# A change to a kernel

A Trainium2 kernel in Tile. Each change is traced through the code before it is run; then its result is given, and at the end why.

## The inputs

The reference program's inputs, by name, type and shape:

~~~text
x: float32 [2, 128, 256]
ctx_1024: float32 [2, 2048, 128]
mask_BxS2_bf1: bool [2, 2048]
L0_xattn_Wq: float32 [256, 2048]
L0_xattn_Wk: float32 [128, 1024]
L0_xattn_Wv: float32 [128, 1024]
L0_xattn_Wo: float32 [2048, 256]
L0_attn_W_in: float32 [256, 512]
L0_attn_conv_w: float32 [256, 256, 4]
L0_attn_conv_b: float32 [256]
L0_attn_W_x: float32 [256, 160]
L0_attn_W_dt: float32 [128, 256]
L0_attn_b_dt: float32 [256]
L0_attn_A_log: float32 [256, 16]
L0_attn_D: float32 [256]
L0_attn_W_out: float32 [256, 256]
L0_ffn_w1: float32 [1024, 256]
L0_ffn_w2: float32 [256, 1024]
L1_xattn_Wq: float32 [256, 256]
L1_xattn_bq: float32 [256]
L1_xattn_Wk: float32 [128, 256]
L1_xattn_bk: float32 [256]
L1_xattn_Wv: float32 [128, 256]
L1_xattn_bv: float32 [256]
L1_xattn_Wkv_dca: float32 [128, 512]
L1_xattn_bkv_dca: float32 [512]
L1_xattn_qn_w: float32 [16]
L1_xattn_qn_b: float32 [16]
L1_xattn_kn_w: float32 [16]
L1_xattn_kn_b: float32 [16]
L1_xattn_kn_dca_w: float32 [16]
L1_xattn_kn_dca_b: float32 [16]
L1_xattn_Wo: float32 [256, 256]
L1_xattn_bo: float32 [256]
L1_attn_qkv: float32 [256, 768]
L1_attn_o_proj: float32 [256, 256]
L1_attn_gamma: float32 [256]
L1_attn_beta: float32 [256]
L1_ffn_gate_W_packed: int32 [2048, 128]
L1_ffn_gate_scales: float32 [2048, 8]
L1_ffn_up_W_packed: int32 [2048, 128]
L1_ffn_up_scales: float32 [2048, 8]
L1_ffn_down_W_packed: int32 [256, 1024]
L1_ffn_down_scales: float32 [256, 64]
L2_xattn_Wq: float32 [256, 2048]
L2_xattn_Wk: float32 [128, 1024]
L2_xattn_Wv: float32 [128, 1024]
L2_xattn_Wo: float32 [2048, 256]
L2_attn_q_w: float32 [256, 256]
L2_attn_q_b: float32 [256]
L2_attn_k_w: float32 [256, 256]
L2_attn_k_b: float32 [256]
L2_attn_v_w: float32 [256, 256]
L2_attn_v_b: float32 [256]
L2_attn_o_w: float32 [256, 256]
L2_attn_o_b: float32 [256]
L2_attn_q_norm_gamma: float32 [16]
L2_attn_q_norm_beta: float32 [16]
L2_attn_k_norm_gamma: float32 [16]
L2_attn_k_norm_beta: float32 [16]
L2_ffn_norm_w: float32 [256]
L2_ffn_router_w: float32 [32, 256]
L2_ffn_w1: float32 [32, 256, 256]
L2_ffn_w2: float32 [32, 128, 256]
L2_ffn_sg: float32 [256, 256]
L2_ffn_su: float32 [256, 256]
L2_ffn_sd: float32 [256, 256]
L3_xattn_Wq: float32 [256, 2048]
L3_xattn_Wk: float32 [128, 1024]
L3_xattn_Wv: float32 [128, 1024]
L3_xattn_Wo: float32 [2048, 256]
L3_attn_in_proj_w: float32 [1288, 256]
L3_attn_out_proj_w: float32 [256, 512]
L3_attn_D: float32 [8]
L3_attn_dt_bias: float32 [8]
L3_attn_A_log: float32 [8]
L3_attn_bnorm_w: float32 [128]
L3_attn_cnorm_w: float32 [128]
L3_attn_ln_w: float32 [256]
L3_attn_ln_b: float32 [256]
L3_ffn_gate_w: float32 [8, 256]
L3_ffn_w13: float32 [8, 512, 256]
L3_ffn_w2: float32 [8, 256, 256]
L3_ffn_sw1: float32 [256, 256]
L3_ffn_sw2: float32 [256, 256]
L3_ffn_sw3: float32 [256, 256]
L3_ffn_expert_bias: float32 [8]
~~~

## The kernel

This version passes the check below. Parts that the changes do not touch are left out, as marked.

~~~python
import math
from contextlib import ExitStack
import numpy as np
import concourse.bass as bass
import concourse.tile as tile
from concourse import mybir
from concourse.masks import make_identity
F32 = mybir.dt.float32
F16 = mybir.dt.float16
BF16 = mybir.dt.bfloat16
I32 = mybir.dt.int32
U8 = mybir.dt.uint8
FP8 = mybir.dt.float8e4
AF = mybir.ActivationFunctionType
ALU = mybir.AluOpType
AX = mybir.AxisListType
P = 128
B = 2
T = 128
D = 256
S = 2048
NCH = 16
NEG = -1e30
RND = 1.5 * 2.0**23
SIZE = {F32: 4, I32: 4, mybir.dt.uint32: 4, F16: 2, BF16: 2, U8: 1}
SLOTS = ((64, 48), (512, 8), (1024, 14), (2048, 10), (4096, 13))
NE, NP = 4, 8
PACE = {}
def bc(ap, axis, n):
    ap = ap.unsqueeze(axis)
    shape = list(ap.shape)
    shape[axis] = n
    return ap.to_broadcast(shape)
class Net:
    def __init__(self, tc, ctx, I):
        self.tc, self.nc, self.I = tc, tc.nc, I
        nc = self.nc
        self.c = ctx.enter_context(tc.tile_pool(name="cst", bufs=1))
        self.s = ctx.enter_context(tc.tile_pool(name="wrk", bufs=1))
        self.pp = ctx.enter_context(tc.tile_pool(name="psm", bufs=1, space=bass.MemoryType.PSUM))
        self.dr = ctx.enter_context(tc.tile_pool(name="drm", bufs=1, space=bass.MemoryType.DRAM))
        self.n = 0
        self.cx, self.kv, self.streams, self.done, self.busy = {}, {}, {}, set(), False
        self.idf = self.const("idf", [P, P], F32)
        make_identity(nc, self.idf)
# ... lines 46 to 51 left out
        nc.gpsimd.memset(self.ones, 1.0)
        self.b14 = self.const("b14", [P, 1], F32)
        nc.gpsimd.memset(self.b14, 10.0 * math.log(2.0))
        self.oneb = self.const("oneb", [P, P], BF16)
        nc.gpsimd.memset(self.oneb, 1.0)
        self.iota = self.const("iota", [P, 32], F32)
        nc.gpsimd.iota(self.iota, [[1, 32]], base=0, channel_multiplier=0, allow_small_or_imprecise_dtypes=True)
# ... lines 59 to 74 left out
    def name(self, s):
        self.n += 1
        return f"{s}_{self.n}"
    def const(self, tag, shape, dt):
        return self.c.tile(shape, dt, tag=tag, name=tag)
    def t(self, tag, shape, dt=F32, bufs=1):
        n = SIZE[dt]
        for k in shape[1:]:
            n *= k
        size, num = next((s, k) for s, k in SLOTS if n <= s)
        return self.s.tile([P] + list(shape[1:]), dt, tag=f"s{size}", name=self.name(tag), bufs=num)[: shape[0]]
    def x_tile(self, b):
        return self.c.tile([P, D], F32, tag=f"x{b}", name=self.name("x"), bufs=2)
    def ps(self, shape=(P, 512), dt=F32):
        tag, k = (("xs", 3), ("bg", 2))[self.th[2]]
        return self.pp.tile(list(shape), dt, tag=tag, name=self.name(tag), bufs=k)
    def acc(self, shape):
        tag = ("xav", "bav")[self.th[2]]
        return self.pp.tile(list(shape), F32, tag=tag, name=self.name(tag), bufs=1)
    def mm(self, out, lhsT, rhs, start, stop):
        self.nc.tensor.matmul(out, lhsT, rhs, start=start, stop=stop)
    def mm3(self, out, lh, ll, rh, rl, start, stop):
        self.mm(out, lh, rh, start, False)
        self.mm(out, lh, rl, False, False)
        self.mm(out, ll, rh, False, stop)
    def tr(self, out, in_):
        n = in_.shape[0]
        self.nc.tensor.transpose(out, in_, self.ident[in_.dtype][:n, :n])
    def split(self, src, hi, lo, scale=None, hi_eng="act", lo_eng="dve"):
        nc = self.nc
        if hi_eng == "act":
            if scale is None:
                nc.scalar.copy(hi, src)
            else:
                nc.scalar.mul(hi, src, scale)
        elif scale is None:
            nc.vector.tensor_copy(hi, src)
        else:
            nc.vector.tensor_scalar(hi, src, scale, None, ALU.mult)
        if scale is not None:
            nc.vector.scalar_tensor_tensor(lo, src, scale, hi, ALU.mult, ALU.subtract)
        elif lo_eng == "pool":
            nc.gpsimd.tensor_tensor(lo, src, hi, ALU.subtract)
        else:
            nc.vector.tensor_tensor(lo, src, hi, ALU.subtract)
    def load(self, tag, name, shape, dt=F32, bufs=1, src=None):
        t = self.t(tag, shape, dt, bufs)
        self.nc.sync.dma_start(t, self.I[name] if src is None else src)
        return t
    def rstd(self, out, var, eps, scale=1.0, tag="rs"):
        nc = self.nc
        n, p = var.shape[-1], var.shape[0]
        h = self.t(f"{tag}h{n}", [P, n], bufs=2)[:p]
        t = self.t(f"{tag}t{n}", [P, n], bufs=2)[:p]
        r = self.t(f"{tag}r{n}", [P, n], bufs=2)[:p]
        nc.vector.tensor_scalar(h, var, 0.5 * scale, 0.5 * eps, ALU.mult, ALU.add)
        ti, ri = t.bitcast(I32), r.bitcast(I32)
        nc.vector.tensor_scalar(ti, h.bitcast(I32), 1, None, ALU.arith_shift_right)
        nc.vector.tensor_scalar(ri, ti, -1.0, float(0x5F3759DF - (1 << 22) - (1 << 31)), ALU.mult, ALU.add)
        for k in range(3):
            if n == 1:
                nc.vector.scalar_tensor_tensor(t, r, h, r, ALU.mult, ALU.mult)
            else:
                nc.vector.tensor_tensor(t, r, r, ALU.mult)
                nc.vector.tensor_tensor(t, t, h, ALU.mult)
            nc.vector.scalar_tensor_tensor(out if k == 2 else r, t, 1.5, r, ALU.subtract, ALU.mult)
    def ln(self, out, x, b, eps=1e-5):
        nc = self.nc
        st = self.t("lnst", [P, 6])
        mv = self.t("lnmv", [P, 2])
        r = self.t("lnr", [P, 1])
        nc.vector.bn_stats(st, x)
        nc.vector.bn_aggr(mv, st)
        self.rstd(r, mv[:, 1:2], eps)
        nc.vector.tensor_scalar(out, x, mv[:, 0:1], r, ALU.subtract, ALU.mult)
    def xnorm(self, x, b):
        xn = self.t("xn", [P, D], bufs=2)
        self.ln(xn, x, b)
        return xn
    def transT(self, src, b, n=2):
        ps = self.ps([P, n, T])
        for k in range(n):
            self.tr(ps[:, k], src[:, k * P : (k + 1) * P])
        return ps
    def xT32(self, xn, b):
        ps = self.transT(xn, b)
        o = self.t("xT", [P, 2, T], bufs=2)
        self.nc.scalar.copy(o, ps)
        return o
    def xT16(self, xn, b):
        ps = self.transT(xn, b)
        h = self.t("xTh", [P, 2, T], F16, bufs=2)
        l = self.t("xTl", [P, 2, T], F16, bufs=2)
        self.split(ps, h, l)
        return h, l
    def prep_ctx(self, b):
        nc = self.nc
        idx = self.t("idx", [P, NCH])
        nc.gpsimd.iota(idx, [[1, NCH]], base=0, channel_multiplier=NCH, allow_small_or_imprecise_dtypes=True)
        I = self.I
        m8 = self.load("m8", "", [P, NCH], U8, src=I["maskN"][b])
        cn = [self.load("cn", "", [P, 8, P], src=I["ctxN"][b][:, 8 * k : 8 * k + 8]) for k in range(2)]
        hs = [slice(1024 * k, 1024 * k + 1024) for k in range(2)]
        mr = [self.load("mr", "", [P, 1024], U8, src=I["maskR"][b : b + 1, h].to_broadcast([P, 1024])) for h in hs]
        cT = [self.load("cT", "", [P, 1024], src=I["ctxT"][b][:, h]) for h in hs]
        mf = self.t("mf", [P, NCH])
        nc.vector.tensor_copy(mf, m8)
        key = self.t("key", [P, NCH])
        nc.vector.memset(key, 1e6)
        nc.vector.copy_predicated(key, m8, idx)
        mn = self.t("mn", [P, 1])
        nc.vector.tensor_reduce(mn, key, AX.X, ALU.min)
        ps = self.ps()
        self.tr(ps[:1, :P], mn)
        m1 = self.t("m1", [1, 1])
        nc.vector.tensor_reduce(m1, ps[:1, :P], AX.X, ALU.min)
        self.mm(ps[:, 256:257], self.ones[:1, :], m1, True, True)
        oh = self.t("oh", [P, NCH])
        nc.vector.tensor_scalar(oh, idx, ps[:, 256:257], None, ALU.is_equal)
        pr = self.ps()
        for j in range(NCH):
            self.mm(pr[:, 0:1], cn[j // 8][:, j % 8], oh[:, j : j + 1], j == 0, j == NCH - 1)
        row = self.t("row", [P, 1])
        nc.vector.tensor_copy(row, pr[:, 0:1])
        h = self.const(f"cTh{b}", [P, S], F16)
        l = self.const(f"cTl{b}", [P, S], F16)
        ah = self.const(f"cah{b}", [P, NCH, P + 1], F16)
        al = self.const(f"cal{b}", [P, NCH, P], F16)
        for k in range(2):
            cs = self.t("cs", [P, 1024])
            nc.vector.tensor_copy(cs, row.to_broadcast([P, 1024]))
            nc.vector.copy_predicated(cs, mr[k], cT[k])
            self.split(cs, h[:, hs[k]], l[:, hs[k]], lo_eng="pool")
        yield 8
        for k in range(2):
            js = slice(8 * k, 8 * k + 8)
            nc.vector.tensor_tensor(cn[k], cn[k], bc(mf[:, js], 2, P), ALU.mult)
            self.split(cn[k], ah[:, js, :P], al[:, js], lo_eng="pool")
        nc.vector.tensor_copy(ah[:, :, P], mf)
        self.cx[b] = h, l, ah, al
        self.done.add(f"ctx{b}")
        yield 4
    def wait(self, key):
        while key not in self.done:
            yield 1
    def xattn(self, b, x, L):
        nc = self.nc
        cTh, cTl, cah, cal = self.cx[b]
        I = self.I
        xT = self.xT32(self.xnorm(x, b), b)
        sc = 1.0 / math.sqrt(128.0)
        st = [dict() for _ in range(8)]
        xg = lambda sh: self.pp.tile(sh, F32, tag="xg", name=self.name("xg"), bufs=1)
        xt = lambda tag, sh, dt=F32, k=1: self.s.tile(sh, dt, tag=tag, name=self.name(tag), bufs=k)
        ya = xt("xya", [P, D], F32, 2)
        def wload(g):
            s = st[g]
            s["wq"] = xt("xwq", [P, 2, D], F32, 2)
            nc.sync.dma_start(s["wq"], I[f"{L}_Wq"][:, :, g * D : (g + 1) * D])
            s["wk"] = xt("xwk", [P, P], F32, 2)
            nc.sync.dma_start(s["wk"], I[f"{L}_WkT"][:, g])
        def wload2(g):
            s = st[g]
            s["wv"] = xt("xwv", [P, P], F32, 2)
            nc.sync.dma_start(s["wv"], I[f"{L}_Wv"][:, g])
            s["wo"] = xt("xwo", [P, 2, D], F32, 2)
            nc.sync.dma_start(s["wo"], I[f"{L}_Wo"][:, 2 * g : 2 * g + 2])
        def qproj(g):
            s = st[g]
            wq = s.pop("wq")
            pq = xg([P, 2, T])
            for i in range(2):
                for c in range(2):
                    self.mm(pq[:, i], wq[:, c, i * P : (i + 1) * P], xT[:, c], c == 0, c == 1)
            q = xt("xq", [P, 2 * T], F32, 2)
            nc.scalar.copy(q, pq.rearrange("p a t -> p (a t)"))
            s["q32"] = q
        def qk(g):
            s = st[g]
            pq = xg([P, 2 * T])
            self.mm(pq, s.pop("wk"), s.pop("q32"), True, True)
            qh = xt("xqh", [P, 2 * T], F16, 3)
            ql = xt("xql", [P, 2 * T], F16, 3)
            self.split(pq, qh, ql)
            s["q"] = qh, ql
        def maxes(g, k):
            s = st[g]
            if k == 0:
                s["mx"] = xt("xmx", [P, 2, 4], F32, 2)
            for i in range(2):
                pt = self.ps()
                self.mm(pt, s["q"][0][:, i * T : (i + 1) * T], cTh[:, 512 * k : 512 * k + 512], True, True)
                nc.vector.tensor_reduce(s["mx"][:, i, k : k + 1], pt, AX.X, ALU.max)
        def mrow(g):
            m = xt("xm", [P, 2], F32, 2)
            nc.vector.tensor_reduce(m, st[g].pop("mx"), AX.X, ALU.max, negate=True)
            hl = xt("xmh", [P, 2, 2], BF16, 2)
            nc.vector.tensor_copy(hl[:, :, 0], m)
            nc.vector.tensor_tensor(hl[:, :, 1], m, hl[:, :, 0], ALU.subtract)
            pm = self.pp.tile([P, 2, T], BF16, tag="xg", name=self.name("xg"), bufs=1)
            for i in range(2):
                self.tr(pm[:2, i], hl[:, i])
            row = xt("xrow", [P, 2, T], BF16, 2)
            nc.vector.tensor_copy(row[:2], pm[:2])
            st[g]["row"] = row[:2].rearrange("p a t -> p (a t)")
            st[g]["P"] = []
        def expo(g, pc):
            qh, ql = st[g]["q"]
            ex = xt("xE", [P, 4, 2 * T], F32, NE)
            for a in range(2):
                pt = self.ps([P, 2, 2 * T])
                for k in range(2):
                    j = 4 * pc + 2 * a + k
                    self.mm(pt[:, k], self.oneb[:2], st[g]["row"], True, False)
                    self.mm3(pt[:, k], cTh[:, j * P : (j + 1) * P], cTl[:, j * P : (j + 1) * P], qh, ql, False, True)
                nc.scalar.activation(ex[:, 2 * a : 2 * a + 2], pt, AF.Exp, bias=self.b14, scale=sc)
            hl = xt("xP", [P, 2, 4, 2 * T], F16, NP)
            ph, pl = hl[:, 0], hl[:, 1]
            self.split(ex, ph, pl, hi_eng="act" if pc % 2 else "dve", lo_eng="pool")
            st[g]["P"].append((ph, pl))
        def av(g, k):
            Pp = st[g]["P"]
            if k == 0:
                st[g]["pa"] = self.pp.tile([P, 2, P + 1], F32, tag="xav", name=self.name("xav"), bufs=1)
            pa = st[g]["pa"]
            i = k // 2
            for j in range(8 * (k % 2), 8 * (k % 2) + 8):
                ph, pl = (z[:, j % 4, i * T : (i + 1) * T] for z in Pp[j // 4])
                self.mm(pa[:, i], ph, cah[:, j], j == 0, False)
                self.mm(pa[:, i, :P], ph, cal[:, j], False, False)
                self.mm(pa[:, i], pl, cah[:, j], False, j == NCH - 1)
            if k < 3:
                return
            rs = xt("xrs", [P, 2, 1], F32, 2)
            nc.vector.tensor_scalar(rs, pa[:, :, P : P + 1], 1e-30, None, ALU.max)
            nc.vector.reciprocal(rs, rs)
            o = xt("xo", [P, 2, P], F32, 1)
            for i in range(2):
                nc.vector.tensor_scalar(o[:, i], pa[:, i, :P], rs[:, i], None, ALU.mult)
            st[g] = {"o": o, "wv": st[g].get("wv"), "wo": st[g].get("wo")}
        def otr(g):
            o = st[g].pop("o")
            po = xg([P, 2, T])
            for i in range(2):
                self.tr(po[:, i], o[:, i])
            oc = xt("xoc", [P, 2 * T], F32, 1)
            nc.scalar.copy(oc, po.rearrange("p a t -> p (a t)"))
            st[g]["oc"] = oc
        def vproj(g):
            pv = xg([P, 2, T])
            self.mm(pv.rearrange("p a t -> p (a t)"), st[g].pop("wv"), st[g].pop("oc"), True, True)
            OT = xt("xOT", [P, 2, T], F32, 1)
            nc.scalar.copy(OT, pv)
            st[g]["OT"] = OT
        def oproj(g):
            OT, wo = st[g].pop("OT"), st[g].pop("wo")
            py = xg([P, D])
            for i in range(2):
                self.mm(py, OT[:, i], wo[:, i], i == 0, i == 1)
            out = self.x_tile(b) if g == 7 else ya
            nc.vector.tensor_tensor(out, py, ya if g else x, ALU.add)
            return out
        ok = lambda g: 0 <= g < 8
        for g in range(2):
            wload(g)
            qproj(g)
            qk(g)
        for k in range(4):
            maxes(0, k)
        yield 8
        for tau in range(40):
            g, k = divmod(tau, 4)
            if k == 0:
                if ok(g + 2):
                    wload(g + 2)
                if ok(g - 1):
                    wload2(g - 1)
                if ok(g):
                    mrow(g)
            if ok(g):
                expo(g, k)
            if k == 0 and ok(g + 2):
                qproj(g + 2)
            if k == 2 and ok(g + 2):
                qk(g + 2)
            if ok(g + 1):
                maxes(g + 1, k)
            e = tau - 5
            if ok(e // 4):
                av(e // 4, e % 4)
            if ok(g - 2):
                if k == 1:
                    otr(g - 2)
                elif k == 2:
                    vproj(g - 2)
                elif k == 3:
                    xo = oproj(g - 2)
            if tau == 28:
                self.busy = False
                self.done.add("first")
            yield 3.9
        yield 2
        return xo
    def softplus(self, out, z, tag):
        nc = self.nc
        sh = list(z.shape)
        e, s, s2, p = (self.t(f"{tag}{k}", sh) for k in range(4))
        nc.vector.scalar_tensor_tensor(e, z, -1.0, z, ALU.mult, ALU.max)
        nc.scalar.activation(e, e, AF.Exp, scale=-1.0)
        nc.vector.tensor_scalar(s, e, 2.0, None, ALU.add)
        nc.vector.reciprocal(s, s)
        nc.vector.tensor_tensor(s, s, e, ALU.mult)
        nc.vector.tensor_tensor(s2, s, s, ALU.mult)
        nc.vector.tensor_scalar(p, s2, 1.0 / 13, None, ALU.mult)
        for k in (11, 9, 7, 5, 3):
            nc.vector.scalar_tensor_tensor(p, p, 1.0 / k, s2, ALU.add, ALU.mult)
        nc.vector.scalar_tensor_tensor(p, p, 1.0, s, ALU.add, ALU.mult)
        nc.vector.tensor_scalar(e, z, 0.0, None, ALU.max)
        nc.vector.scalar_tensor_tensor(out, p, 2.0, e, ALU.mult, ALU.add)
    def mamba(self, b, x):
        nc = self.nc
        t = lambda tag, sh, dt=F32: self.t(f"ma_{tag}", sh, dt)
        I = self.I
        vec = self.load("ma_vec", "L0a_vec", [P, 2, 19])
# ... lines 399 to 404 left out
        A = t("A", [P, 2, 16])
        nc.vector.tensor_scalar(A, vec[:, :, 3:], 88.7, None, ALU.min)
        nc.scalar.activation(A, A, AF.Exp)
        dm = t("dm", [P, 2, 16])
        nc.vector.reciprocal(dm, A)
        nc.vector.tensor_scalar(dm, dm, 200.0, None, ALU.mult)
        nc.vector.tensor_scalar(A, A, -1.0, None, ALU.mult)
        sel = t("sel", [64, 32], F16)
        nc.vector.tensor_tensor(sel, self.idf[:64, :32], self.idf[:64, 32:64], ALU.add)
        xn = self.xnorm(x, b)
        xT = self.xT32(xn, b)
        yield 5
        ps = self.ps([P, 4, T])
        for n in range(4):
            for c in range(2):
                self.mm(ps[:, n], Win[:, c, n * P : (n + 1) * P], xT[:, c], c == 0, c == 1)
        xcp = t("xcp", [P, 2, T + 3])
        nc.vector.memset(xcp[:, :, 0:3], 0.0)
        nc.scalar.copy(xcp[:, :, 3:], ps[:, 0:2])
        sr = t("sr", [P, 2, T])
        th = t("th", [P, 2, T])
        nc.scalar.activation(th, ps[:, 2:4], AF.Tanh, scale=0.5)
        nc.vector.scalar_tensor_tensor(sr, th, 1.0, ps[:, 2:4], ALU.add, ALU.mult)
        yield 4
        pc = self.ps([P, 2, T])
        for o in range(2):
            for c in range(2):
                for k in range(4):
                    self.mm(pc[:, o], conv[c][:, k, o * P : (o + 1) * P], xcp[:, c, k : k + T],
                            c == 0 and k == 0, c == 1 and k == 3)
        xs = t("xs", [P, 2, T])
        nc.vector.tensor_tensor(xs, pc, bc(cb, 2, T), ALU.add)
        th2 = t("th2", [P, 2, T])
        u = t("u", [P, 2, T])
        nc.scalar.activation(th2, xs, AF.Tanh, scale=0.5)
        nc.vector.tensor_scalar(u, xs, 0.5, None, ALU.mult)
        nc.vector.scalar_tensor_tensor(u, th2, 1.0, u, ALU.add, ALU.mult)
# ... lines 442 to 447 left out
        dl = t("dl", [P, T])
        nc.scalar.copy(dl, pd[:, 0])
        bch = t("bch", [64, T], F16)
        nc.vector.tensor_copy(bch, pd[:64, 1])
        nc.vector.tensor_tensor(bch[32:64], pd[32:64, 1], bch[32:64], ALU.subtract)
        pe = self.ps([P, 2, T])
        for o in range(2):
# ... lines 455 to 463 left out
        def bcast(n0):
            pb = self.ps([P, 4, T])
            for k in range(4):
                self.mm(pb[:, k], sel[:, n0 + k : n0 + k + 1].to_broadcast([64, P]), bch, True, True)
            return pb
        f = lambda a: a.rearrange("p n t -> p (n t)")
        for o in range(2):
            for half in range(2):
# ... lines 472 to 492 left out
        po = self.ps([P, D])
# ... lines 494 to 497 left out
        xo = self.x_tile(b)
# ... lines 499 to 530 left out
        nc.vector.tensor_reduce(am, src, AX.X, ALU.max, apply_absolute_value=True)
        nc.vector.tensor_scalar(am, am, 1e-5, None, ALU.max)
        sc = self.t(f"{tag}sc", [P, 1])
# ... lines 534 to 541 left out
    def bitffn(self, b, x):
# ... lines 543 to 545 left out
        pt = self.ps([P, 2, T], BF16)
# ... lines 547 to 549 left out
        nc.scalar.copy(qT, pt)
        yield from self.wait("bit")
        w = self.bw
        nc.vector.tensor_tensor(am, am, w["mw1"], ALU.mult)
# ... lines 554 to 566 left out
        pt = self.ps([P, 8, T], BF16)
# ... lines 568 to 572 left out
        py = self.ps([P, D])
# ... lines 574 to 576 left out
        xo = self.x_tile(b)
# ... lines 578 to 580 left out
    def gelu2(self, out, h, h2):
        nc = self.nc
        nc.vector.tensor_scalar(h2, h2, 0.044715, 1.0, ALU.mult, ALU.add)
        nc.vector.tensor_tensor(h2, h2, h, ALU.mult)
        nc.scalar.activation(h2, h2, AF.Tanh, scale=0.7978845608028654)
        nc.vector.scalar_tensor_tensor(out, h2, 1.0, h, ALU.add, ALU.mult)
    def center(self, w, n):
        nc = self.nc
        p = w.shape[0]
        g = w.rearrange("p (h d) -> p h d", d=16)
        m = self.t("ctr", [P, n], bufs=2)[:p]
        nc.vector.tensor_reduce(m, g, AX.X, ALU.add)
        nc.vector.tensor_scalar(m, m, 1.0 / 16, None, ALU.mult)
        nc.vector.tensor_tensor(g, g, bc(m, 2, 16), ALU.subtract)
    def ln16(self, k, g, bt, tag):
        nc = self.nc
        p = k.shape[0]
        k3 = k.rearrange("p (h d) -> p h d", d=16)
        sq = self.t(f"{tag}sq", [P, D])[:p]
        nc.scalar.activation(sq, k, AF.Square)
        v = self.t(f"{tag}v", [P, 16])[:p]
        nc.vector.tensor_reduce(v, sq.rearrange("p (h d) -> p h d", d=16), AX.X, ALU.add)
        self.rstd(v, v, 1e-6, 1.0 / 16)
        nc.vector.tensor_tensor(k3, k3, bc(v, 2, 16), ALU.mult)
        nc.vector.tensor_tensor(k3, k3, bc(g[:p], 1, 16), ALU.mult)
        nc.vector.tensor_tensor(k3, k3, bc(bt[:p], 1, 16), ALU.add)
    def prep_x1(self):
        nc = self.nc
        I = self.I
# ... lines 610 to 616 left out
        self.split(wt, wh, wl, scale=256.0, hi_eng="dve")
        self.xw = self.dr.tile([P, 3, D], F32, tag="x1w", name="x1w")
        for b in range(B):
            KS = self.dr.tile([8, P, S], F16, tag=f"x1k{b}", name=f"x1k{b}")
            VS = self.dr.tile([8, P, NCH, 34], F32, tag=f"x1v{b}", name=f"x1v{b}")
            DS = self.dr.tile([P, 2, 2, 8, 16], F32, tag=f"x1d{b}", name=f"x1d{b}")
            KR = KS.rearrange("r (i k e) s -> k (r i) e s", i=2, k=4)
            nc.sync.dma_start(KR[3], I["ones16"].to_broadcast([16, 16, S]))
            V = [self.t("x1_V", [P, 4, 4, 34]) for _ in range(2)]
            for v in V:
                nc.vector.memset(v.rearrange("p r j (i e) -> p (r j i) e", e=17)[:, :, 16:17], 1.0)
            for a in range(4):
# ... lines 629 to 632 left out
                K = self.t("x1_K", [P, 4, D])
# ... lines 634 to 686 left out
            KD = self.t("x1_KD", [P, 2, 2, 8, 16])
# ... lines 688 to 698 left out
    def prep_sa(self):
        nc = self.nc
        self.sw = self.dr.tile([2, P, 3, D], F32, tag="saw", name="saw")
        for i, k in enumerate("qk"):
            w = self.t("sa_w", [P, 3, D])
            nc.sync.dma_start(w[:, :2], self.I[f"L2a_{k}"])
            nc.sync.dma_start(w[:, 2], self.I["L2a_vec"][:, D * i : D * i + D].to_broadcast([P, D]))
            self.center(w.rearrange("p c d -> p (c d)"), 48)
            nc.sync.dma_start(self.sw[i], w)
            yield 4
        self.done.add("sa")
    def x1(self, b, x):
        nc = self.nc
        I = self.I
        M = P - 1
# ... lines 714 to 721 left out
        xT = self.xT32(xn, b)
        yield 6
        yield from self.wait(f"x1{b}")
        KSd, VSd, DSd = self.kv[b]
        Wq = self.load("x1_Wq", "", [P, 3, D], src=self.xw)
        KD = self.load("x1_KD", "", [P, 2, 2, 8, 16], src=DSd)
        KD, VD = KD[:, 0], KD[:, 1]
        pq = self.ps([P, D])
# ... lines 730 to 737 left out
        nc.vector.tensor_tensor(qa, q3, bc(w["kb"], 1, 16), ALU.mult)
        nc.vector.tensor_reduce(qb, qa, AX.X, ALU.add)
        nc.vector.tensor_tensor(qa, q3, bc(w["kw"], 1, 16), ALU.mult)
        QS = t("QS", [P, 16, 64], F16)
# ... lines 742 to 747 left out
        QB = t("QB", [P, 8, 2, T], F16)
# ... lines 749 to 751 left out
        def stackq(r0, n):
            pt = self.ps([P, n, T], F16)
            for r in range(n):
                self.tr(pt[:, r], QS[:, 2 * (r0 + r) : 2 * (r0 + r) + 2].rearrange("p a e -> p (a e)"))
            nc.vector.tensor_copy(QB[0:64, r0 : r0 + n, 0], pt[0:64])
            nc.scalar.copy(QB[64:128, r0 : r0 + n, 1], pt[64:128])
        stackq(0, 8)
        pt = self.transT(q, b)
# ... lines 760 to 768 left out
        nc.scalar.activation(ed, ed, AF.Exp, scale=0.25)
# ... lines 770 to 772 left out
        pt = self.transT(ed.rearrange("p h k -> p (h k)"), b)
        eT = t("eT", [P, 2, T])
        nc.scalar.copy(eT, pt)
        po = self.ps([P, D])
# ... lines 777 to 781 left out
        mx = t("mx", [P, 16, 4])
        m = t("m", [P, 16])
        ks = {}
        V = {}
        def maxima(r, a):
            if a == 0:
                ks[r] = t("KS", [P, NCH, P], F16)
                nc.sync.dma_start(ks[r].rearrange("p j s -> p (j s)"), KSd[r])
            i, a = divmod(a, 4)
            pt = self.ps([P, 4, P])
            self.mm(pt[:, :, :M], QB[:, r, i], ks[r][:, 4 * a : 4 * a + 4, :M], True, True)
            nc.vector.tensor_reduce(mx[:, 2 * r + i, a : a + 1], pt[:, :, :M], AX.XY, ALU.max)
        def setmax(r):
            h = slice(2 * r, 2 * r + 2)
            nc.vector.tensor_reduce(m[:, h], mx[:, h], AX.X, ALU.max, negate=True)
            nc.vector.tensor_copy(QS[:, h, 50], m[:, h])
            nc.vector.tensor_tensor(QS[:, h, 51], m[:, h], QS[:, h, 50], ALU.subtract)
            stackq(r, 1)
        OT = []
# ... lines 801 to 844 left out
        py = self.ps([P, D])
        for c in range(2):
            self.mm(py, oT[:, c], Wo[:, c], c == 0, c == 1)
        xo = self.x_tile(b)
# ... lines 849 to 852 left out
    def causal(self, b, x):
# ... lines 854 to 856 left out
        wo = self.load("ca_o", "L1a_o", [P, 2, D])
# ... lines 858 to 864 left out
        xT = self.xT32(xa, b)
        yield 6
        pq = self.ps([P, 4, T])
# ... lines 868 to 870 left out
        qk = t("qk", [P, 4, T])
        nc.scalar.copy(qk, pq)
        pv = self.ps([P, D])
# ... lines 874 to 877 left out
        pc = self.ps([P, T])
# ... lines 879 to 887 left out
        nc.scalar.activation(e, e, AF.Exp, bias=m, scale=1.0 / 16, accum_out=s)
        nc.vector.reciprocal(s, s)
        pt = self.transT(e, b, 1)
# ... lines 891 to 893 left out
        po = self.ps([P, D])
# ... lines 895 to 899 left out
        py = self.ps([P, D])
        for c in range(2):
            self.mm(py, oT[:, c], wo[:, c], c == 0, c == 1)
        xo = self.x_tile(b)
        nc.vector.tensor_tensor(xo, py, xn, ALU.add)
        yield 6
        return xo
    def dequant(self, W, c, a, sc, q):
        nc = self.nc
        n = 512 // q
# ... lines 910 to 922 left out
    def prep_fp4(self):
        nc = self.nc
        I = self.I
        self.fw = {k: self.dr.tile([4, P, 2, 2, 512], F16, tag=f"fw_{k}", name=f"fw_{k}") for k in "gud"}
        for blk in range(4):
            for k in "gud":
# ... lines 929 to 939 left out
                W = self.t("fp_W", [P, 2, 2, 512], F16)
# ... lines 941 to 944 left out
    def fp4ffn(self, b, x):
        nc = self.nc
        xn = self.xnorm(x, b)
        pt = self.ps([P, 2, T])
# ... lines 949 to 953 left out
        self.split(pt, xh, xl)
        yield from self.wait("fp4")
        py = self.acc([P, D])
        for n in range(0, 16, 4):
            W = {k: self.load("fp_W", "", [P, 2, 2, 512], F16, src=self.fw[k][n // 4]) for k in "gud"}
# ... lines 959 to 981 left out
        xo = self.x_tile(b)
# ... lines 983 to 985 left out
    def selfattn(self, b, x):
# ... lines 987 to 993 left out
        for i, k in enumerate(("qg", "qb", "kg", "kb")):
            w[k + "n"] = vec[:, 512 + 16 * i : 528 + 16 * i]
        yield from self.wait("sa")
        for i, k in enumerate("qk"):
            w[k] = self.load(f"sa_{k}", "", [P, 3, D], src=self.sw[i])
            w["b" + k] = w[k][:, 2]
        xn = self.xnorm(x, b)
        xT = self.xT32(xn, b)
# ... lines 1002 to 1012 left out
        pt = self.transT(r["q"], b)
# ... lines 1014 to 1016 left out
        KB = [t("KB", [P, 8, T]) for _ in range(2)]
        for hf in range(2):
            nc.vector.tensor_tensor(KB[hf], bc(pk[:, hf], 1, 8), bc(self.bmask, 2, T), ALU.mult)
        E = []
# ... lines 1021 to 1036 left out
        po = self.acc([P, D])
# ... lines 1038 to 1050 left out
        py = self.ps([P, D])
        for c in range(2):
            self.mm(py, oT[:, c], w["o"][:, c], c == 0, c == 1)
        xo = self.x_tile(b)
# ... lines 1055 to 1060 left out
        th = self.t(f"{tag}th", [P, n, P], bufs=2)
# ... lines 1062 to 1069 left out
        pt = self.transT(a.rearrange("p n i -> p (n i)"), b, n)
# ... lines 1071 to 1089 left out
        pl = self.ps([P, 32])
# ... lines 1091 to 1095 left out
        nc.vector.tensor_reduce(m, pl, AX.X, ALU.max, negate=True)
        nc.scalar.activation(p, pl, AF.Exp, bias=m, accum_out=s)
# ... lines 1098 to 1111 left out
        py = self.acc([P, D])
        ps = self.ps([P, 2, 2, P])
# ... lines 1114 to 1131 left out
        xo = self.x_tile(b)
# ... lines 1133 to 1135 left out
    def topidx(self, val, b):
        nc = self.nc
        m8 = self.t("m8", [P, 8])
        i8 = self.t("i8", [P, 8], mybir.dt.uint32)
        ix = self.t("ix", [P, 8])
        nc.vector.max(m8, val)
        nc.vector.max_index(i8, m8, val)
        nc.vector.tensor_copy(ix, i8)
        return ix
    def ssd(self, b, x):
# ... lines 1146 to 1166 left out
        def proj(i):
            p = self.ps([P, cols[i][1]])
            for c in range(2):
                self.mm(p, uT[:, c], win[i][:, c], c == 0, c == 1)
            return p
# ... lines 1172 to 1185 left out
        R = t("R", [P, 8, T])
# ... lines 1187 to 1193 left out
        nc.scalar.activation(zz, pz, AF.Tanh, scale=0.5)
# ... lines 1195 to 1198 left out
        G = t("G", [P, T])
        nc.vector.tensor_tensor(G, pg, self.up, ALU.mult)
        yield 6
        E = t("E", [P, 8, T])
# ... lines 1203 to 1208 left out
        py = self.ps()
# ... lines 1210 to 1214 left out
        nc.vector.tensor_tensor(xs3, xs3, bc(w["D"], 2, 64), ALU.mult)
        nc.vector.tensor_tensor(xs, xs, py, ALU.add)
        nc.vector.scalar_tensor_tensor(xs, xs, 0.5, zz, ALU.mult, ALU.mult)
        pt = self.transT(xs, b, 4)
        yT = t("yT", [P, 4, T])
        nc.scalar.copy(yT, pt)
        po = self.ps([P, D])
# ... lines 1222 to 1224 left out
        xo = self.x_tile(b)
# ... lines 1226 to 1228 left out
    def qdq(self, out, v, n, eng2):
# ... lines 1230 to 1232 left out
        A = self.t("qd_A", [P, n * 32])
        v3 = v.rearrange("p (n k) -> p n k", k=32)
        nc.vector.tensor_reduce(am, v3, AX.X, ALU.max, apply_absolute_value=True)
# ... lines 1236 to 1246 left out
    def prep_mx(self):
        nc = self.nc
        self.mw = {}
        for k, n in (("w13", 8), ("w2", 4)):
            W = self.mw[k] = self.dr.tile([n, P, 2, 512], BF16, tag=f"mw_{k}", name=f"mw_{k}")
            for i in range(n):
# ... lines 1253 to 1257 left out
                for c in range(2):
                    for a in range(4):
                        self.tr(pt[:, c, a], q[:, a, c])
                wt = self.t("mx_wt", [P, 2, 512], BF16)
                nc.scalar.copy(wt, pt.rearrange("p c a n -> p c (a n)"))
                nc.sync.dma_start(W[i], wt)
                yield 2
        self.done.add("mx")
    def mx(self, b, x):
        nc = self.nc
        t = lambda tag, sh, dt=F32: self.t(f"mx_{tag}", sh, dt)
        gate = self.load("mx_gate", "L3f_gate", [P, 2, 8])
        s13 = self.load("mx_s13", "L3f_s13", [P, 2, 512])
# ... lines 1271 to 1273 left out
        xn = self.xnorm(x, b)
        xT = self.xT32(xn, b)
        yield 5
        pl = self.ps([P, 8])
        for c in range(2):
            self.mm(pl, xT[:, c], gate[:, c], c == 0, c == 1)
        sc, ch, tmp = t("sc", [P, 8]), t("ch", [P, 8]), t("tmp", [P, 8])
        nc.scalar.activation(sc, pl, AF.Tanh, scale=0.5)
        nc.vector.tensor_scalar(sc, sc, 0.5, 0.5, ALU.mult, ALU.add)
        nc.vector.tensor_tensor(ch, sc, eb, ALU.add)
        ix = self.topidx(ch, b)
        wk, s = t("wk", [P, 2]), t("s", [P, 1])
        oh = t("oh", [P, 2, 8])
        DG = t("DG", [P, 2, 8, T], BF16)
        for k in range(2):
            nc.vector.tensor_scalar(oh[:, k], self.iota[:, :8], ix[:, k : k + 1], None, ALU.is_equal)
            nc.vector.scalar_tensor_tensor(tmp, oh[:, k], 1.0, sc, ALU.mult, ALU.mult, accum_out=wk[:, k : k + 1])
            for e in range(8):
                nc.vector.tensor_scalar(DG[:, k, e], self.idb, oh[:, k, e : e + 1], None, ALU.mult)
        nc.vector.tensor_scalar(s, wk[:, 0:1], wk[:, 1:2], 1e-20, ALU.add, ALU.add)
        nc.vector.reciprocal(s, s)
        r = t("r", [P, 2, D])
        for k in range(2):
            nc.vector.tensor_scalar(wk[:, k : k + 1], wk[:, k : k + 1], s, None, ALU.mult)
            nc.vector.tensor_scalar(r[:, k], xn, wk[:, k : k + 1], None, ALU.mult)
        yield 8
        yield from self.wait("mx")
        def route(r):
            q = t("q", [P, 2, D], BF16)
            self.qdq(q.rearrange("p k d -> p (k d)"), r.rearrange("p k d -> p (k d)"), 16, nc.vector)
            M = []
            for k in range(2):
                m = t("M", [P, 2, 8, T], BF16)
                for c in range(2):
                    for a in range(2):
                        pt = self.ps([P, 4, T])
                        self.mm(pt, q[:, k, c * P : (c + 1) * P], DG[:, k, 4 * a : 4 * a + 4], True, True)
                        nc.scalar.copy(m[:, c, 4 * a : 4 * a + 4], pt)
                M.append(m)
            return M
        M = route(r)
# ... lines 1315 to 1317 left out
        for k in range(2):
            ph = self.ps()
            for e in range(8):
                for c in range(2):
                    self.mm(ph, M[k][:, c, e], w[e][:, c], e + c == 0, e + c == 8)
            th = t("th", [P, D])
            nc.scalar.activation(th, ph[:, :D], AF.Tanh, scale=0.5)
            nc.vector.scalar_tensor_tensor(th, th, 1.0, ph[:, :D], ALU.add, ALU.mult)
            nc.vector.scalar_tensor_tensor(h[:, k], th, 0.5, ph[:, D:], ALU.mult, ALU.mult)
            yield 5
        M = route(h)
        yield 8
        py = self.acc([P, D])
        ps = self.ps([P, 2, 2, P])
        for c in range(2):
            self.mm(ps.rearrange("p a g n -> p (a g n)"), xT[:, c], s13[:, c], c == 0, c == 1)
        aT = self.swiglu(ps.rearrange("p a g n -> p a (g n)"), 2, None, b, "mx_s")
        for c in range(2):
            self.mm(py, aT[:, c], s2[:, c], c == 0, False)
        yield 4
        for a in range(4):
            w = self.load("mx_w2", "", [P, 2, 2, D], BF16, src=self.mw["w2"][a].rearrange("p c (e n) -> p c e n", e=2))
            for k in range(2):
                for e in range(2):
                    for c in range(2):
                        self.mm(py, M[k][:, c, 2 * a + e], w[:, c, e], False, a == 3 and k + e + c == 3)
        xo = self.x_tile(b)
        nc.vector.tensor_tensor(xo, py, x, ALU.add)
        yield 6
        return xo
    def chain(self, b):
        me = self.th
        self.streams[b] = me
        me[4] = b
        me[2] = None
        x = self.x_tile(b)
        self.nc.sync.dma_start(x, self.I["x"][b])
        if b:
            yield from self.wait("first")
        yield from self.wait(f"ctx{b}")
        for f in (self.xattn0, self.mamba, self.bitffn, self.x1, self.causal, self.fp4ffn, self.xattn2, self.selfattn,
                  self.moe, self.xattn3, self.ssd, self.mx):
            if f in (self.xattn0, self.xattn2, self.xattn3):
                me[2] = None
                while self.busy or self.other()[2] == 0 and not self.other()[3]:
                    yield 1
                self.busy = True
                me[2], me[3] = 0, True
            else:
                self.swap()
            me[6] = PACE.get((f.__name__, b), 1.0)
            x = yield from f(b, x)
            me[2], me[3] = None, False
        self.nc.sync.dma_start(self.O[b], x)
    def other(self):
        return self.streams.get(1 - self.th[4], [0, 0, None, False])
    def swap(self):
        if self.th[4] is not None:
            self.th[2] = 1 if self.other()[2] != 1 else 0
    def drive(self, gens):
        th = [[0.0, g, 1, False, None, k, 1.0] for k, g in enumerate(gens)]
        res = {}
        while th:
            self.th = a = min(th, key=lambda z: z[0])
            try:
                a[0] += next(a[1]) * a[6]
            except StopIteration as e:
                res[a[5]] = e.value
                th.remove(a)
        return res
    def xattn0(self, b, x):
        return self.xattn(b, x, "L0")
    def xattn2(self, b, x):
        return self.xattn(b, x, "L2")
    def xattn3(self, b, x):
        return self.xattn(b, x, "L3")
    def back(self):
        for f in (lambda: self.prep_ctx(1), self.prep_bit, self.prep_x1, self.prep_sa, self.prep_fp4, self.prep_mx):
            self.th[6] = PACE.get((getattr(f, "__name__", "ctx"), 2), 1.0)
            yield from f()
    def run(self, out):
        self.O = out
        self.drive([self.prep_ctx(0)])
        self.drive([self.chain(0), self.chain(1), self.back()])
def layout(inputs):
    A = {k: np.asarray(v) for k, v in inputs.items()}
    o = {}
    ct = A["ctx_1024"]
    c4 = ct.reshape(B, P, NCH, 128)
    o["ctxT"] = c4.transpose(0, 3, 2, 1).reshape(B, P, S)
    o["ctxN"] = c4
    o["ctxD"] = c4[:, P - 1].transpose(0, 2, 1)
    mk = A["mask_BxS2_bf1"].reshape(B, P, NCH)
    mk = mk.view(np.uint8) if mk.dtype == np.bool_ else mk
    o["maskN"] = mk
    o["maskR"] = mk.transpose(0, 2, 1).reshape(B, S)
# ... lines 1414 to 1419 left out
    def rows(w, q):
        return w.reshape(q, P, -1).transpose(1, 0, 2)
# ... lines 1422 to 1454 left out
    def pairs(g, u):
        return rows(np.stack([g.reshape(D, 2, P), u.reshape(D, 2, P)], 2).reshape(D, 512), 2)
# ... lines 1457 to 1472 left out
def kernel(**inputs):
    import concourse.bacc as bacc
    from concourse.bass_utils import run_bass_kernel_spmd
    arrays = layout(inputs)
    nc = bacc.Bacc("TRN2", target_bir_lowering=False, num_devices=1)
    I = {k: nc.dram_tensor(f"in_{k}", v.shape, mybir.dt.from_np(v.dtype), kind="ExternalInput").ap() for k, v in arrays.items()}
    out = nc.dram_tensor("out", (B, T, D), F32, kind="ExternalOutput").ap()
    with tile.TileContext(nc, schedule_with_timeline_sim=True) as tc:
        with ExitStack() as ctx:
            Net(tc, ctx, I).run(out)
    r = run_bass_kernel_spmd(nc, [{f"in_{k}": v for k, v in arrays.items()}], core_ids=[0])
    return r.results[0]["out"]
~~~

## The check

Each version is built for the chip and then run in the instruction-level simulator with its race detector on. The run must end, and the outputs must be finite and agree with the reference within bounds. A version can fail by a data race, a semaphore race, a deadlock, NaN or inf, wrong values, a read of memory that it has not written, or a refusal by the build. The simulator fills memory that was never written with NaN and refuses most reads of bytes that still belong to an earlier tile. Tile gives a tile its slot at its first write; tiles of one tag take their slots in the order in which the code first writes them, while other ready work may be reordered; a deadlock over slots is found when the kernel is built. The race detector takes semaphore waits and drains, with what follows from them, as order. Queue order serves between TensorE's matmuls and transposes, except in the row-tile case below; on another engine it does not order a compute instruction's write after an earlier compute instruction's read, whatever the distance. It also counts as data races, when nothing orders them, two engines on one PSUM bank and 32-partition quadrant, reads included; two matmuls from different row tiles of one tiling mode into one bank and quadrant; and two Pool instructions in which different Q7 cores both read or both write the same 16 partitions, the cores being counted from each operand's start partition. A wait on an engine's compute instruction covers its earlier compute instructions. Most reads of SBUF or PSUM bytes last written under another tensor's name are refused, padding included.

## Change 1, to the kernel above

~~~diff
--- before.py
+++ after.py
@@ -23,8 +23,9 @@
 NEG = -1e30
 RND = 1.5 * 2.0**23
 SIZE = {F32: 4, I32: 4, mybir.dt.uint32: 4, F16: 2, BF16: 2, U8: 1}
-SLOTS = ((64, 48), (512, 8), (1024, 14), (2048, 10), (4096, 13))
-NE, NP = 4, 8
+SLOTS = ((64, 48), (512, 8), (1024, 14), (2048, 10), (4096, 10))
+NE, NP, NT = 4, 4, 10
+LAG, FREE, HP = 5, 14, 100
 PACE = {}
 def bc(ap, axis, n):
     ap = ap.unsqueeze(axis)
@@ -89,8 +90,8 @@
         tag, k = (("xs", 3), ("bg", 2))[self.th[2]]
         return self.pp.tile(list(shape), dt, tag=tag, name=self.name(tag), bufs=k)
     def acc(self, shape):
-        tag = ("xav", "bav")[self.th[2]]
-        return self.pp.tile(list(shape), F32, tag=tag, name=self.name(tag), bufs=1)
+        tag, k = (("xv", 2), ("bav", 1))[self.th[2]]
+        return self.pp.tile(list(shape), F32, tag=tag, name=self.name(tag), bufs=k)
     def mm(self, out, lhsT, rhs, start, stop):
         self.nc.tensor.matmul(out, lhsT, rhs, start=start, stop=stop)
     def mm3(self, out, lh, ll, rh, rl, start, stop):
@@ -224,7 +225,7 @@
         xT = self.xT32(self.xnorm(x, b), b)
         sc = 1.0 / math.sqrt(128.0)
         st = [dict() for _ in range(8)]
-        xg = lambda sh: self.pp.tile(sh, F32, tag="xg", name=self.name("xg"), bufs=1)
+        hd = [dict() for _ in range(16)]
         xt = lambda tag, sh, dt=F32, k=1: self.s.tile(sh, dt, tag=tag, name=self.name(tag), bufs=k)
         ya = xt("xya", [P, D], F32, 2)
         def wload(g):
@@ -242,137 +243,126 @@
         def qproj(g):
             s = st[g]
             wq = s.pop("wq")
-            pq = xg([P, 2, T])
+            xg = self.pp.tile([P, 2 * T], F32, tag="xv", name=self.name("xv"), bufs=2)
             for i in range(2):
                 for c in range(2):
-                    self.mm(pq[:, i], wq[:, c, i * P : (i + 1) * P], xT[:, c], c == 0, c == 1)
-            q = xt("xq", [P, 2 * T], F32, 2)
-            nc.scalar.copy(q, pq.rearrange("p a t -> p (a t)"))
-            s["q32"] = q
+                    self.mm(xg[:, i * T : (i + 1) * T], wq[:, c, i * P : (i + 1) * P], xT[:, c], c == 0, c == 1)
+            s["q32"] = xt("xq", [P, 2 * T], F32, 2)
+            nc.scalar.copy(s["q32"], xg)
         def qk(g):
             s = st[g]
-            pq = xg([P, 2 * T])
-            self.mm(pq, s.pop("wk"), s.pop("q32"), True, True)
-            qh = xt("xqh", [P, 2 * T], F16, 3)
-            ql = xt("xql", [P, 2 * T], F16, 3)
-            self.split(pq, qh, ql)
+            xg = self.pp.tile([P, 2 * T], F32, tag="xv", name=self.name("xv"), bufs=2)
+            self.mm(xg, s.pop("wk"), s.pop("q32"), True, True)
+            qh = xt("xqh", [P, 2 * T], F16, 2)
+            ql = xt("xql", [P, 2 * T], F16, 2)
+            self.split(xg, qh, ql)
             s["q"] = qh, ql
-        def maxes(g, k):
-            s = st[g]
+        def scores(h, k):
+            qh, ql = (z[:, (h % 2) * T : (h % 2 + 1) * T] for z in st[h // 2]["q"])
             if k == 0:
-                s["mx"] = xt("xmx", [P, 2, 4], F32, 2)
+                hd[h]["m"] = xt("xm", [P, 2], F32, 6)
+            m = hd[h]["m"][:, k : k + 1]
+            mx = xt("xmx", [P, 2], F32, 2)
+            pts = []
+            for a in range(2):
+                pt = self.ps()
+                r = slice(1024 * k + 512 * a, 1024 * k + 512 * a + 512)
+                self.mm3(pt, qh, ql, cTh[:, r], cTl[:, r], True, True)
+                nc.vector.tensor_reduce(mx[:, a : a + 1], pt, AX.X, ALU.max)
+                pts.append(pt)
+            nc.vector.tensor_reduce(m, mx, AX.X, ALU.max)
+            bi = xt("xbi", [P, 1], F32, 2)
+            nc.vector.tensor_scalar(bi, m, -sc, 10.0 * math.log(2.0), ALU.mult, ALU.add)
+            ex = xt("xE", [P, 1024], F32, NE)
+            for a in range(2):
+                nc.scalar.activation(ex[:, 512 * a : 512 * a + 512], pts[a], AF.Exp, bias=bi, scale=sc)
+            hl = xt("xP", [P, 2, 1024], F16, NP)
+            self.split(ex, hl[:, 0], hl[:, 1], hi_eng="act" if k else "dve", lo_eng="pool")
+            pT = hd[h][k] = xt("xPT", [P, 16, T], F16, NT)
+            nc.sync.dma_start(pT, hl.rearrange("p a s -> p (a s)"), transpose=True)
+        def av(h, k):
+            pT = hd[h].pop(k)
+            if k == 0:
+                hd[h]["pa"] = self.pp.tile([P, 2, P + 1], F32, tag="xv", name=self.name("xv"), bufs=2)
+            pa = hd[h]["pa"][:, k]
+            for j in range(8):
+                c = 8 * k + j
+                self.mm(pa, pT[:, j], cah[:, c], j == 0, False)
+                self.mm(pa[:, :P], pT[:, j], cal[:, c], False, False)
+                self.mm(pa, pT[:, 8 + j], cah[:, c], False, j == 7)
+            if k == 0:
+                return
+            m, pa = hd[h]["m"], hd[h]["pa"]
+            M, w = xt("xM", [P, 1], F32, 2), xt("xw", [P, 2], F32, 2)
+            rs, t = xt("xrs", [P, 2], F32, 2), xt("xr", [P, 1], F32, 2)
+            nc.vector.tensor_reduce(M, m, AX.X, ALU.max)
+            nc.vector.tensor_scalar(w, m, M, None, ALU.subtract)
+            nc.scalar.activation(w, w, AF.Exp, scale=sc)
             for i in range(2):
-                pt = self.ps()
-                self.mm(pt, s["q"][0][:, i * T : (i + 1) * T], cTh[:, 512 * k : 512 * k + 512], True, True)
-                nc.vector.tensor_reduce(s["mx"][:, i, k : k + 1], pt, AX.X, ALU.max)
-        def mrow(g):
-            m = xt("xm", [P, 2], F32, 2)
-            nc.vector.tensor_reduce(m, st[g].pop("mx"), AX.X, ALU.max, negate=True)
-            hl = xt("xmh", [P, 2, 2], BF16, 2)
-            nc.vector.tensor_copy(hl[:, :, 0], m)
-            nc.vector.tensor_tensor(hl[:, :, 1], m, hl[:, :, 0], ALU.subtract)
-            pm = self.pp.tile([P, 2, T], BF16, tag="xg", name=self.name("xg"), bufs=1)
-            for i in range(2):
-                self.tr(pm[:2, i], hl[:, i])
-            row = xt("xrow", [P, 2, T], BF16, 2)
-            nc.vector.tensor_copy(row[:2], pm[:2])
-            st[g]["row"] = row[:2].rearrange("p a t -> p (a t)")
-            st[g]["P"] = []
-        def expo(g, pc):
-            qh, ql = st[g]["q"]
-            ex = xt("xE", [P, 4, 2 * T], F32, NE)
-            for a in range(2):
-                pt = self.ps([P, 2, 2 * T])
-                for k in range(2):
-                    j = 4 * pc + 2 * a + k
-                    self.mm(pt[:, k], self.oneb[:2], st[g]["row"], True, False)
-                    self.mm3(pt[:, k], cTh[:, j * P : (j + 1) * P], cTl[:, j * P : (j + 1) * P], qh, ql, False, True)
-                nc.scalar.activation(ex[:, 2 * a : 2 * a + 2], pt, AF.Exp, bias=self.b14, scale=sc)
-            hl = xt("xP", [P, 2, 4, 2 * T], F16, NP)
-            ph, pl = hl[:, 0], hl[:, 1]
-            self.split(ex, ph, pl, hi_eng="act" if pc % 2 else "dve", lo_eng="pool")
-            st[g]["P"].append((ph, pl))
-        def av(g, k):
-            Pp = st[g]["P"]
-            if k == 0:
-                st[g]["pa"] = self.pp.tile([P, 2, P + 1], F32, tag="xav", name=self.name("xav"), bufs=1)
-            pa = st[g]["pa"]
-            i = k // 2
-            for j in range(8 * (k % 2), 8 * (k % 2) + 8):
-                ph, pl = (z[:, j % 4, i * T : (i + 1) * T] for z in Pp[j // 4])
-                self.mm(pa[:, i], ph, cah[:, j], j == 0, False)
-                self.mm(pa[:, i, :P], ph, cal[:, j], False, False)
-                self.mm(pa[:, i], pl, cah[:, j], False, j == NCH - 1)
-            if k < 3:
-                return
-            rs = xt("xrs", [P, 2, 1], F32, 2)
-            nc.vector.tensor_scalar(rs, pa[:, :, P : P + 1], 1e-30, None, ALU.max)
-            nc.vector.reciprocal(rs, rs)
-            o = xt("xo", [P, 2, P], F32, 1)
-            for i in range(2):
-                nc.vector.tensor_scalar(o[:, i], pa[:, i, :P], rs[:, i], None, ALU.mult)
-            st[g] = {"o": o, "wv": st[g].get("wv"), "wo": st[g].get("wo")}
+                nc.vector.tensor_scalar(rs[:, i : i + 1], pa[:, i, P:], w[:, i : i + 1], None, ALU.mult)
+            nc.vector.tensor_scalar(t, rs[:, :1], rs[:, 1:], 1e-30, ALU.add, ALU.max)
+            nc.vector.reciprocal(t, t)
+            nc.vector.tensor_scalar(w, w, t, None, ALU.mult)
+            if h % 2 == 0:
+                st[h // 2]["o"] = xt("xo", [P, 2, P], F32, 2)
+            o = st[h // 2]["o"][:, h % 2]
+            nc.vector.tensor_scalar(o, pa[:, 0, :P], w[:, :1], None, ALU.mult)
+            nc.vector.scalar_tensor_tensor(o, pa[:, 1, :P], w[:, 1:], o, ALU.mult, ALU.add)
         def otr(g):
             o = st[g].pop("o")
-            po = xg([P, 2, T])
+            xg = self.pp.tile([P, 2 * T], F32, tag="xv", name=self.name("xv"), bufs=2)
             for i in range(2):
-                self.tr(po[:, i], o[:, i])
-            oc = xt("xoc", [P, 2 * T], F32, 1)
-            nc.scalar.copy(oc, po.rearrange("p a t -> p (a t)"))
-            st[g]["oc"] = oc
+                self.tr(xg[:, i * T : (i + 1) * T], o[:, i])
+            st[g]["oc"] = xt("xoc", [P, 2 * T], F32, 1)
+            nc.scalar.copy(st[g]["oc"], xg)
         def vproj(g):
-            pv = xg([P, 2, T])
-            self.mm(pv.rearrange("p a t -> p (a t)"), st[g].pop("wv"), st[g].pop("oc"), True, True)
-            OT = xt("xOT", [P, 2, T], F32, 1)
-            nc.scalar.copy(OT, pv)
-            st[g]["OT"] = OT
+            xg = self.pp.tile([P, 2 * T], F32, tag="xv", name=self.name("xv"), bufs=2)
+            self.mm(xg, st[g].pop("wv"), st[g].pop("oc"), True, True)
+            st[g]["OT"] = xt("xOT", [P, 2 * T], F32, 1)
+            nc.scalar.copy(st[g]["OT"], xg)
         def oproj(g):
             OT, wo = st[g].pop("OT"), st[g].pop("wo")
-            py = xg([P, D])
+            xg = self.pp.tile([P, D], F32, tag="xv", name=self.name("xv"), bufs=2)
             for i in range(2):
-                self.mm(py, OT[:, i], wo[:, i], i == 0, i == 1)
+                self.mm(xg, OT[:, i * T : (i + 1) * T], wo[:, i], i == 0, i == 1)
             out = self.x_tile(b) if g == 7 else ya
-            nc.vector.tensor_tensor(out, py, ya if g else x, ALU.add)
+            nc.vector.tensor_tensor(out, xg, ya if g else x, ALU.add)
             return out
-        ok = lambda g: 0 <= g < 8
+        ok = lambda h: 0 <= h < 16
         for g in range(2):
             wload(g)
-            qproj(g)
-            qk(g)
-        for k in range(4):
-            maxes(0, k)
-        yield 8
-        for tau in range(40):
-            g, k = divmod(tau, 4)
-            if k == 0:
-                if ok(g + 2):
-                    wload(g + 2)
-                if ok(g - 1):
-                    wload2(g - 1)
-                if ok(g):
-                    mrow(g)
-            if ok(g):
-                expo(g, k)
-            if k == 0 and ok(g + 2):
-                qproj(g + 2)
-            if k == 2 and ok(g + 2):
-                qk(g + 2)
-            if ok(g + 1):
-                maxes(g + 1, k)
-            e = tau - 5
-            if ok(e // 4):
-                av(e // 4, e % 4)
-            if ok(g - 2):
-                if k == 1:
-                    otr(g - 2)
-                elif k == 2:
-                    vproj(g - 2)
-                elif k == 3:
-                    xo = oproj(g - 2)
-            if tau == 28:
+        qproj(0)
+        qk(0)
+        yield 5
+        for h in range(16 + LAG + 4):
+            e = h - LAG
+            if h % 2 == 0 and ok(h):
+                if ok(h + 4):
+                    wload(h // 2 + 2)
+                wload2(h // 2)
+            if ok(h):
+                with self.tc.high_priority(HP):
+                    scores(h, 0)
+            if ok(h + 2 - h % 2):
+                (qk if h % 2 else qproj)(h // 2 + 1)
+            if ok(e):
+                av(e, 0)
+            yield 3.3
+            if e % 2 == 0 and ok(e - 2):
+                otr(e // 2 - 1)
+            if e % 2 and ok(e - 3):
+                vproj((e - 3) // 2)
+            if e % 2 == 0 and ok(e - 4):
+                xo = oproj(e // 2 - 2)
+            if ok(h):
+                with self.tc.high_priority(HP):
+                    scores(h, 1)
+            if ok(e):
+                av(e, 1)
+            if h == FREE:
                 self.busy = False
                 self.done.add("first")
-            yield 3.9
+            yield 3.3
         yield 2
         return xo
     def softplus(self, out, z, tag):
~~~

### Trace

1. Hunks in order.
- Constants: the `SLOTS` class of 4096 goes from 13 to 10; `NP` goes from 8 to 4; `NT = 10`, `LAG = 5`, `FREE = 14` and `HP = 100` are new.
- `acc`: PSUM tag `xav` (1) becomes `xv` (2); `bav` is unchanged.
- `xattn` projections: tag `xg` becomes `xv`; `xqh`/`xql` go from 3 to 2.
- `maxes`, `mrow` and `expo` become `scores(h, k)`: tags `xm` (6), `xmx`, `xbi`, `xE`, `xP`, and `xPT` (10) filled by a DMA transpose.
- `av` works on halves of one head and merges two partial softmaxes with `xM`, `xw`, `xrs`, `xr`; `xo` goes to 2.
- The main loop runs `range(25)` with a lag of five heads.

2. PSUM banks. Before: xs 3, bg 2, xg 1, xav 1, bav 1 = 8. After: xs 3, bg 2, xv 2, bav 1 = 8. `[P, 2, P + 1]` in F32 is 1032 bytes, one bank. The count closes at 8.

3. Is a partial sum lost in `av`? Half 0 runs 24 matmuls into `pa[:, 0]`, with start at j=0 and stop at j=7. Half 1 then starts in the same bank. By the Trainium skill's PSUM page, a start clears bits over the bank, not data, and half 0 needs no more additions. Columns 0..128 and 129..257 are disjoint. Closed.

4. Indices of the transpose. `hl` is [128 queries, 2048] and `pT` is [128, 16, 128], so block j holds columns 128j..128j+127. Blocks 0..7 are the high part and 8..15 the low part. `ctxT` puts chunk n at columns 128n..128n+127, and `cah[:, 8 * k + j]` is the same chunk. Operands agree: K is context, M is queries, N is 129.

5. Is the transpose legal? It is F16, writes SBUF, has 128 partitions and is issued from `nc.sync`. The DMA page requires 2-byte data, a multiple of 16 partitions and HWDGE; all hold. Every printed transpose is on one issuing engine, so the two-stream corruption does not arise from the printed lines.

6. Values. Each half uses its own maximum, so exp peaks at 2^10, which fits F16. The weights are exp(sc(m_k − M)), the denominator is the weighted sum of both `pa[:, i, P:]`, and output halves are added with the same weights. A fully masked half gives zero sums through `ah[:, :, P] = mf`, and the max with 1e-30 guards both. The mathematics closes.

7. Slots in one stream. At h=5, `scores(5, 0)` wants the 11th `xPT` with 10 live: heads 0..4, two each. It waits for `av(0, 0)`, which needs a `xv` slot and an older pT, neither depending on the 11th. `xm` holds heads 0..5 = 6. `xqh` with 2: `qk(g+1)` at h=2g+1 needs q(g−1), last read by `scores(2g-1, 1)`. `xwv`/`xwo` with 2: `wload2(2)` at h=4 waits for `vproj(0)` at h=8 and `oproj(0)` at h=9, and neither depends on that load. No cycle.

8. Slots with two streams. `self.busy = False` at h=14 lets the second stream in. Its first `xm` waits for `av(10, 1)` of the first stream, whose pT already exists. Near the end, the first stream's pa(15) and the second's pa(0) can hold both `xv` slots while `vproj(6)` waits. `av(15, 1)` needs no new `xv` tile, so it may run ahead and free one. No cycle found.

9. SBUF growth: does it fit? `xP` falls from 8×4096 to 4×4096 = −16384. `xPT` adds 10×4096 = +40960. `SLOTS` gives −12288. `xqh`/`xql` −1024, `xrow` −1024, `xo` +1024. Small tags at 32 bytes each: `xm` +128, `xbi`, `xM`, `xw`, `xr` +256, `xmh` −64. Net +11584 bytes, large enough to add up the whole.

10. Total after, per partition, shared tags: 64×48 + 512×8 + 1024×14 + 2048×10 + 4096×10 = 3072 + 4096 + 14336 + 20480 + 40960 = 82944. The classes reach full size: `cn` is 4096, `r` in `mx` 2048, `xn` 1024, `dl` 512, `m` [P,16] 64.

11. `x…` tags after: `xya` 2048, `xwq` 4096, `xwk` 1024, `xwv` 1024, `xwo` 4096, `xq` 2048, `xqh`+`xql` 2048 = 16384. `xE` 16384, `xP` 16384, `xPT` 40960 = 73728. `xo` 2048, `xoc` 1024, `xOT` 1024 = 4096. Small: `xm` 192 and six tags of 64 = 576. Sum 94784.

12. Constants: `cTh`/`cTl` for two batches 4×4096 = 16384; `cah` 2×4128 and `cal` 2×4096 = 16448; x tiles 4×1024 = 4096. Sum 36928. Total 82944 + 94784 + 36928 = 214656. To this add `idf` 512, `oneb` 256, `iota` 128, `b14` 32, giving 215584, and the left-out constants (`idb`, `up`, `ones`, `bmask` among them) only add.

13. Limit: the Trainium skill's SBUF page gives 224 KiB less 16 KiB of descriptor scratch, about 208 KiB = 212992 bytes. The excess is at least 2592 bytes. Cross-check on the passing version: 215584 − 11584 = 204000, which leaves about 8,800 bytes for the unseen constants, so the accounting agrees with a passing build. All these tags sit in pools opened for the whole kernel by `ctx.enter_context`, so none overlaps another in space.

14. Left-out lines in `__init__` can raise the sum but not lower it. Other operands are legal: Pool touches only SBUF `ex` and `hl`; `scalar_tensor_tensor(o, pa[:, 1, :P], w[:, 1:], o, ...)` has one PSUM tensor input. Every new tile is written before it is read: `m[:, 0:1]` and `m[:, 1:2]` by the two `scores` calls, and `mx` column by column.

15. Weighing. Logic, values, banks and slot order close. The space sum exceeds the limit on every schedule and would be met when the pools are laid out, before any run. The remaining doubt is the exact usable size, since the margin is a few KiB. The forecast is a refusal by the build for lack of SBUF.

Verdict before the run: the build refuses it (chance of passing: 24 in 100).

### Result

The version was refused by the build.

~~~text
ValueError: Not enough space for pool "wrk" with 173.5625 kb per partition, max_allocated=0 in MemoryType.SB. There was 168.03125 kb per partition left
  Pool allocated at kernel.py:40
  line 1471, in kernel: with ExitStack() as ctx:
~~~

## Trying a fix

Steps 9 to 13 found this. The message's 173.5625 kb for "wrk" is their 82944 + 94784 = 177728 bytes; the 168.03125 kb left is 172064, so 5664 bytes must go. One buffer less of both `xE` and `xP` returns 8192 and leaves `NT` and `LAG`.

~~~diff
--- before.py
+++ after.py
@@ -25,5 +25,5 @@
 SIZE = {F32: 4, I32: 4, mybir.dt.uint32: 4, F16: 2, BF16: 2, U8: 1}
 SLOTS = ((64, 48), (512, 8), (1024, 14), (2048, 10), (4096, 10))
-NE, NP, NT = 4, 4, 10
+NE, NP, NT = 3, 3, 10
 LAG, FREE, HP = 5, 14, 100
 PACE = {}
~~~

The pool shrinks to 165.5625 kb, 2.46875 kb under what was left. An `xE` slot waits only for its split, an `xP` slot for its transpose, and that one for an older `av`, so the shorter rings add no cycle in the printed code. Likely risks are a slot deadlock that the refusal hid, since the 4096 class fell to 10 with many users left out, or a fault in the new transpose path. Chance of passing: 66 in 100.

The patched version passed the check.

The pass confirms that three buffers each of `xE` and `xP` bring `wrk` within the space left, and the slot deadlock and the transpose fault named as risks did not appear. The patch cures the fault, since the pool reserves one slot less at each of `xE` and `xP`. It gives up one buffer of run-ahead at each of the two tags; `NT`, `LAG` and the `SLOTS` line stay. The patched version was not run on a chip.

## Why change 1 failed

All tags of a pool that stays open for the whole kernel take their space together when no tile is placed with `offset=`, each its slots times its largest tile, and the sum must fit in what the pools before it leave. The message itself gives that remainder, so the exact total of SBUF is not needed. Before the change `wrk` took 166144 bytes and had 5920 to spare; `xPT` was not there, and the growth of 11584 used up that spare and more.

On a chip. The build refuses this version, so no program exists and nothing reaches a chip.

The trace in hindsight. The forecast was right, by the true cause. Steps 9 to 13 decided it, and the sum of steps 10 and 11 is the message's figure to the byte. Step 13 gave the excess as "at least 2592 bytes"; the real one is 5664. With a limit of about 212,800, `cst` holds about 40,700, so the left-out constants add about 2,900 to the 37856 counted in step 12. Step 15's doubt about the exact usable size did not matter, because the message gives what was left for `wrk`. The refusal came when the pools were laid out, so steps 3, 4 and 6 to 8 on accumulation, the indices of the transpose, values and slot order were not tested on this version. The patched version, which keeps those lines and shortens only two rings, passed.

To carry over. When a change adds, grows or trims tags in an SBUF pool whose tiles are placed without `offset=`, sum over all its tags the slots times the largest tile in bytes, and compare with what the other pools open at the same time leave, counting left-out tiles as a further addition.
